# A change to a kernel

A Trainium2 kernel in raw Bass. Each change is traced through the code before it is run; then its result is given, and at the end why.

## The inputs

The reference program's inputs, by name, type and shape:

~~~text
x: float32 [32, 256, 256]
cond_1024: float32 [32, 256]
L0_cond_router_w: float32 [8, 256]
L0_cond_router_t_w: float32 [8, 256]
L0_cond_router_bias: float32 [8]
L0_cond_sw1: float32 [512, 256]
L0_cond_sw3: float32 [512, 256]
L0_cond_sw2: float32 [256, 512]
L0_cond_rw1: float32 [8, 128, 256]
L0_cond_rw2: float32 [8, 256, 128]
L1_cond_Wx: float32 [256, 256]
L1_cond_Wh: float32 [256, 256]
L1_cond_b: float32 [256]
~~~

## The kernel

This version passes the check below.

~~~python
from contextlib import ExitStack
import concourse.bass as bass
from concourse import mybir
F32 = mybir.dt.float32
F32R = mybir.dt.float32r
BF16 = mybir.dt.bfloat16
F16 = mybir.dt.float16
ALU = mybir.AluOpType
ACT = mybir.ActivationFunctionType
AX = mybir.AxisListType
P = 128
BATCH, TIME, DIM = 32, 256, 256
EXPERTS = 8
HIDDEN_SHARED = 512
STEPS = 16
TOK = STEPS * BATCH
CHUNKS = TIME // STEPS
KT = DIM // P
SHARED = HIDDEN_SHARED // P
BLOCKS = SHARED + EXPERTS
TILES = 2 * SHARED + EXPERTS
LAG = 4
EPS = 1e-9
H_SCALE = 2.0 ** 12
W_SCALE = 2.0 ** 13
PRODUCTS = [[0, 1], [0]]
EXPONENT = 0x7F800000
BIAS_ROWS = 96
RING = [0, 1, 2] * 5 + [1]
W1, W3, W2, R1, R2, WX = 0, 1024, 2048, 3072, 5120, 7168
W_COLS = 7680
GROUP = 1024
GROUPS = [(a, min(a + GROUP, W_COLS)) for a in range(0, W_COLS, GROUP)]
WH, COND, RW, RT, RB, RANK = 0, 512, 576, 592, 608, 616
S_COLS = 624
DOWN = {0: [(10, (0, 1), 1)], 1: [(11, (0, 1), 1)],
        4: [(0, (0,), 0)], 5: [(0, (1,), 0)], 6: [(1, (0,), 0)], 7: [(1, (1,), 0)],
        8: [(2, (0, 1), 0)], 9: [(3, (0, 1), 0)],
        **{10 + e: [(4 + e, (0, 1), 0)] for e in range(6)}}
ROUTER_OPS = 27
SCALE_OPS, WH_OPS, B_OPS = 5, 5, 11
LOGIT_OPS = 3
def moe_rnn(nc, x_in, w_in, s_in, b_in, scratch, out):
    with ExitStack() as ctx:
        def sb(name, shape, dt=F32):
            return ctx.enter_context(nc.sbuf_tensor(name, shape, dt))
        def pb(name, shape):
            return ctx.enter_context(nc.psum_tensor(name, shape, F32))
        def sem(name):
            return ctx.enter_context(nc.semaphore(name))
        w_raw = sb("w_raw", [P, W_COLS - 4 * GROUP])
        w_hi = sb("w_hi", [P, W_COLS], F32R)
        w_lo = sb("w_lo", [P, W_COLS], F32R)
        small = sb("small", [P, S_COLS])
        x = [sb(f"x{p}", [P, KT, TOK]) for p in range(2)]
        x_hi = [sb(f"x_hi{p}", [P, KT, TOK], F32R) for p in range(2)]
        x_lo = [sb(f"x_lo{p}", [P, KT, TOK], F32R) for p in range(2)]
        x1 = [sb(f"x1_{p}", [P, KT, TOK]) for p in range(2)]
        x1_hi = sb("x1_hi", [P, KT, TOK], F32R)
        x1_lo = sb("x1_lo", [P, KT, TOK], F32R)
        h = [sb(f"h{p}", [P, KT, TOK]) for p in range(2)]
        h_part = [[sb(f"h_part{n}_{s}", [P, KT, BATCH], F16) for s in range(2)] for n in range(2)]
        wh_part = [sb(f"wh_part{n}", [P, KT * DIM], F16) for n in range(2)]
        row_max = sb("row_max", [P, 1])
        wh_max = sb("wh_max", [P, 1])
        wh_inv = sb("wh_inv", [P, 1])
        x_factor = sb("x_factor", [P, 1])
        tanh_scale = sb("tanh_scale", [P, 1])
        wh_rest = sb("wh_rest", [P, KT * DIM])
        b_raw = sb("b_raw", [BIAS_ROWS, DIM])
        b_part = [sb(f"b_part{n}", [BIAS_ROWS, DIM], BF16) for n in range(3)]
        b_rows = sb("b_rows", [BIAS_ROWS, DIM], BF16)
        ones = sb("ones", [BIAS_ROWS, TOK], BF16)
        gate_bc = [sb(f"gate_bc{p}", [P, EXPERTS, TOK]) for p in range(2)]
        g = [sb(f"g{i}", [P, TOK]) for i in range(2)]
        u = sb("u", [P, TOK])
        hs = [sb(f"hs{i}", [P, TOK]) for i in range(2)]
        hs_hi = [sb(f"hs_hi{i}", [P, TOK], F32R) for i in range(3)]
        hs_lo = [sb(f"hs_lo{i}", [P, TOK], F32R) for i in range(3)]
        rw_pad = sb("rw_pad", [P, KT, P], F32R)
        t_bias = sb("t_bias", [BATCH, EXPERTS])
        route_t = sb("route_t", [BATCH, STEPS, 32])
        logit = sb("logit", [BATCH, STEPS, EXPERTS])
        score = sb("score", [BATCH, STEPS, EXPERTS])
        sel = sb("sel", [BATCH, STEPS, EXPERTS])
        hit = sb("hit", [BATCH, STEPS, EXPERTS])
        first = sb("first", [BATCH, STEPS, EXPERTS])
        second = sb("second", [BATCH, STEPS, EXPERTS])
        top = sb("top", [BATCH, STEPS])
        den = sb("den", [BATCH, STEPS])
        inv = sb("inv", [BATCH, STEPS])
        big = sb("big", [BATCH, STEPS])
        comb = sb("comb", [BATCH, STEPS, 32])
        comb_t = [sb(f"comb_t{p}", [32, TOK]) for p in range(2)]
        gelu_probe = sb("gelu_probe", [BATCH, 1])
        up = [pb(f"up{i}", [P, TOK]) for i in range(3)]
        acc = [pb(f"acc{m}", [P, TOK]) for m in range(KT)]
        rec = pb("rec", [P, KT, TOK])
        route = pb("route", [P, 512])
        small_loaded = sem("small_loaded")
        w_loaded = [sem(f"w_loaded{i}") for i in range(len(GROUPS))]
        x_loaded = [sem(f"x_loaded{p}") for p in range(2)]
        comb_stored = sem("comb_stored")
        gate_loaded = [sem(f"gate_loaded{p}") for p in range(2)]
        out_stored = [sem(f"out_stored{p}") for p in range(2)]
        w_hi_done = sem("w_hi_done")
        w_lo_done = sem("w_lo_done")
        w_rest_done = sem("w_rest_done")
        rw_cleared = sem("rw_cleared")
        rw_hi_done = sem("rw_hi_done")
        rw_lo_done = sem("rw_lo_done")
        comb_cleared = sem("comb_cleared")
        x_hi_done = sem("x_hi_done")
        x_lo_done = sem("x_lo_done")
        t_bias_done = sem("t_bias_done")
        t_bias_copied = sem("t_bias_copied")
        route_done = sem("route_done")
        score_done = sem("score_done")
        router_step = sem("router_step")
        up_done = sem("up_done")
        down_done = sem("down_done")
        act_done = sem("act_done")
        u_done = sem("u_done")
        hs_done = sem("hs_done")
        hi_done = sem("hi_done")
        lo_done = sem("lo_done")
        x1_done = sem("x1_done")
        x1_hi_done = sem("x1_hi_done")
        x1_lo_done = sem("x1_lo_done")
        wx_done = sem("wx_done")
        rec_done = sem("rec_done")
        h_done = sem("h_done")
        part_done = [sem(f"part{n}_done") for n in range(2)]
        b_loaded = sem("b_loaded")
        row_max_done = sem("row_max_done")
        wh_max_done = sem("wh_max_done")
        scale_step = sem("scale_step")
        wx_scaled = sem("wx_scaled")
        wh_step = sem("wh_step")
        b_step = sem("b_step")
        out_done = sem("out_done")
        block = ctx.enter_context(nc.Block())
        def schedule(eng, prologue, body):
            prologue()
            body(0, 0, new=True, one=False, two=False, nxt=True)
            body(1, 1, new=True, one=True, two=False, nxt=True)
            body(2, 0, new=True, one=True, two=True, nxt=True)
            with eng.Fori(1, CHUNKS // 2 - 1) as pair:
                body(pair * 2 + 1, 1, new=True, one=True, two=True, nxt=True)
                body(pair * 2 + 2, 0, new=True, one=True, two=True, nxt=True)
            body(CHUNKS - 1, 1, new=True, one=True, two=True, nxt=False)
            body(CHUNKS, 0, new=False, one=True, two=True, nxt=False)
            body(CHUNKS + 1, 1, new=False, one=False, two=True, nxt=False)
        def steps_of(c, i, one, two):
            if known(c, CHUNKS - 1):
                if i < LAG:
                    return [(2, STEPS - LAG + i)]
                if i < 8:
                    return [(1, i - LAG)]
                r = i - LAG + (i - 7) // 2
                return [(1, r)] if i % 2 else [(1, r), (1, r + 1)]
            if i < LAG:
                return [(2, STEPS - LAG + i)] if two and not known(c, CHUNKS) else []
            return [(1, i - LAG)] if one else []
        def raw(n):
            a, b = GROUPS[n]
            if R1 <= a < WX:
                return gate_bc[1][:, :, :].rearrange("p e n -> p (e n)")[:, a - R1:b - R1]
            return w_raw[:, a:b] if a < R1 else w_raw[:, a - 4 * GROUP:b - 4 * GROUP]
        def known(c, n):
            return isinstance(c, int) and c == n
        def below(c, n):
            return isinstance(c, int) and c < n
        def nth(c, par):
            return c * 8 + (16 - 8 * par)
        @block.sync
        def _(sp):
            def load_x(c, par):
                sp.dma_start(x[par][:, :, :], x_in[bass.ts(c, P), :].rearrange("p (k n) -> p k n", k=KT)
                             ).then_inc(x_loaded[par], 16)
            def load_w(n):
                a, b = GROUPS[n]
                sp.dma_start(raw(n), w_in[:, a:b]).then_inc(w_loaded[n], 16)
            def gates(c, par):
                sp.wait_ge(router_step, c * ROUTER_OPS + ROUTER_OPS)
                if not below(c, 2):
                    sp.wait_ge(gate_loaded[par], nth(c - 2, par))
                rows = scratch[par * EXPERTS:(par + 1) * EXPERTS, :]
                sp.dma_start(rows, comb_t[par][0:EXPERTS, :]).then_inc(comb_stored, 16)
                sp.wait_ge(comb_stored, c * 16 + 16)
                if not below(c, 2):
                    sp.wait_ge(hs_done, c * BLOCKS - BLOCKS)
                if known(c, 1):
                    sp.wait_ge(w_rest_done, 5)
                flat = rows.rearrange("(o e) n -> o (e n)", o=1)
                sp.dma_start(gate_bc[par][:, :, :].rearrange("p e n -> p (e n)"),
                             flat.broadcast_to([P, EXPERTS * TOK])).then_inc(gate_loaded[par], 16)
            def prologue():
                load_x(0, 0)
                load_w(0)
                load_w(1)
                load_x(1, 1)
                for n in range(2, len(GROUPS)):
                    load_w(n)
            def body(c, par, new, one, two, nxt):
                if known(c, 0):
                    gates(0, 0)
                if nxt and not known(c, 0):
                    sp.wait_ge(x1_done, c * KT)
                    load_x(c + 1, 1 - par)
                if two:
                    sp.wait_ge(out_done, c - 1)
                    sp.dma_start(out[bass.ts(c - 2, P), :].rearrange("p (k n) -> p k n", k=KT),
                                 x1[par][:, :, :]).then_inc(out_stored[par], 16)
                if nxt:
                    gates(c + 1, 1 - par)
            schedule(sp, prologue, body)
            for par in range(2):
                sp.wait_ge(out_stored[par], 16 * (CHUNKS // 2))
        @block.tensor
        def _(pe):
            def three(dst, col, hi, lo, start, stop, inc=None):
                wh, wl = w_hi[:, col:col + P], w_lo[:, col:col + P]
                pe.matmul(dst, wh, hi, start=start, stop=False, skip_group_check=True)
                pe.matmul(dst, wh, lo, start=False, stop=False, skip_group_check=True)
                mm = pe.matmul(dst, wl, hi, start=False, stop=stop, skip_group_check=True)
                if inc is not None:
                    mm.then_inc(inc, 1)
            def router(c, par):
                if known(c, 0):
                    pe.wait_ge(rw_lo_done, 1)
                    pe.wait_ge(t_bias_copied, 1)
                else:
                    pe.wait_ge(router_step, c * ROUTER_OPS + (1 - ROUTER_OPS))
                pe.wait_ge(x_lo_done, c + 1)
                for k in range(KT):
                    for part in (x_hi, x_lo):
                        mm = pe.matmul(route[:, :], rw_pad[:, k, :], part[par][:, k, :],
                                       start=(k == 0 and part is x_hi),
                                       stop=(k == KT - 1 and part is x_lo))
                mm.then_inc(route_done, 1)
            def recur(q, r):
                cols = slice(r * BATCH, (r + 1) * BATCH)
                if known(q, 0) and r == 0:
                    pe.wait_ge(wh_step, 1)
                    for m in range(KT):
                        for k in range(KT):
                            mm = pe.matmul(rec[:, m, cols],
                                           small[:, WH + k * DIM + m * P:WH + k * DIM + (m + 1) * P],
                                           small[:, COND + k * BATCH:COND + (k + 1) * BATCH],
                                           start=False, stop=(k == KT - 1), skip_group_check=True)
                    mm.then_inc(rec_done, 1)
                    return
                if known(q, 0) and r == 1:
                    pe.wait_ge(wh_step, WH_OPS)
                for n in range(2):
                    pe.wait_ge(part_done[n], q * STEPS + r)
                    for m in range(KT):
                        for k in range(KT):
                            for w in PRODUCTS[n]:
                                mm = pe.matmul(rec[:, m, cols],
                                               wh_part[w][:, k * DIM + m * P:k * DIM + (m + 1) * P],
                                               h_part[n][(r - 1) % 2][:, k, :], start=False,
                                               stop=(n == 1 and k == KT - 1 and w == PRODUCTS[1][-1]),
                                               skip_group_check=True)
                mm.then_inc(rec_done, 1)
            def input_part(q):
                if known(q, 0):
                    pe.wait_ge(b_step, B_OPS)
                else:
                    pe.wait_ge(h_done, q * STEPS)
                for m in range(KT):
                    pe.matmul(rec[:, m, :], b_rows[:, m * P:(m + 1) * P], ones[:, :],
                              start=True, stop=False, skip_group_check=True)
                for k in range(KT):
                    pe.wait_ge(x1_lo_done, q * KT + (k + 1))
                    for m in range(KT):
                        last = k == KT - 1 and m == KT - 1
                        three(rec[:, m, :], WX + k * DIM + m * P, x1_hi[:, k, :], x1_lo[:, k, :],
                              False, False, wx_done if last else None)
            def up_waits(c, i):
                back, prev = 0, i - 1
                while RING[prev % TILES] != RING[i]:
                    prev -= 1
                if prev < 0:
                    back, prev = 1, prev + TILES
                if not (known(c, 0) and back):
                    if prev >= 2 * SHARED:
                        pe.wait_ge(act_done, c * BLOCKS + (prev - SHARED + 1 - back * BLOCKS))
                    elif prev % 2:
                        pe.wait_ge(hs_done, c * BLOCKS + (prev // 2 + 1 - back * BLOCKS))
                    else:
                        pe.wait_ge(u_done, c * SHARED + (prev // 2 + 1 - back * SHARED))
                if i == 0:
                    pe.wait_ge(x_lo_done, c + 1)
                if known(c, 0):
                    if i < 2:
                        pe.wait_ge(w_lo_done, i + 1)
                    if i in (8, 12):
                        pe.wait_ge(w_rest_done, i // 4)
            def up_tile(c, i, par, ks):
                if ks[0] == 0:
                    up_waits(c, i)
                for k in ks:
                    if i < 2 * SHARED:
                        col = (W3 if i % 2 else W1) + k * HIDDEN_SHARED + (i // 2) * P
                    else:
                        col = R1 + (i - 2 * SHARED) * DIM + k * P
                    three(up[RING[i]][:, :], col, x_hi[par][:, k, :], x_lo[par][:, k, :],
                          k == 0, k == KT - 1, up_done if k == KT - 1 else None)
            def down(c, b, ms):
                if ms[0] == 0:
                    pe.wait_ge(lo_done, c * BLOCKS + (b + 1))
                    if b == 0 and not known(c, 0):
                        pe.wait_ge(x1_done, c * KT)
                    if known(c, 0) and b in (0, 4, 8):
                        pe.wait_ge(w_rest_done, {0: 1, 4: 4, 8: 5}[b])
                for m in ms:
                    col = (W2 + b * DIM if b < SHARED else R2 + (b - SHARED) * DIM) + m * P
                    three(acc[m][:, :], col, hs_hi[b % 3][:, :], hs_lo[b % 3][:, :],
                          b == 0, b == BLOCKS - 1, down_done if m == KT - 1 else None)
            def prologue():
                pe.wait_ge(small_loaded, 16)
                for k in range(KT):
                    mm = pe.matmul(route[0:BATCH, 0:EXPERTS],
                                   small[:, COND + k * BATCH:COND + (k + 1) * BATCH],
                                   small[:, RT + k * EXPERTS:RT + (k + 1) * EXPERTS],
                                   start=(k == 0), stop=(k == KT - 1))
                mm.then_inc(t_bias_done, 1)
                router(0, 0)
            def body(c, par, new, one, two, nxt):
                for i in range(STEPS):
                    steps = steps_of(c, i, one, two)
                    for back, r in steps[:1]:
                        recur(c - back, r)
                    if new and i == 3:
                        up_tile(c, 3, par, (1,))
                    elif new:
                        up_tile(c, i, par, (0, 1))
                    if new and i == 2:
                        up_tile(c, 3, par, (0,))
                    for back, r in steps[1:]:
                        recur(c - back, r)
                    if i == LAG + 2 and nxt:
                        router(c + 1, 1 - par)
                    for b, ms, back in DOWN.get(i, []):
                        if back and one:
                            down(c - 1, b, ms)
                        if not back and new:
                            down(c, b, ms)
                    if i == LAG - 1 and one:
                        if known(c, 1):
                            pe.wait_ge(w_rest_done, 6)
                        input_part(c - 1)
            schedule(pe, prologue, body)
        @block.scalar
        def _(act):
            def split_w(n):
                a, b = GROUPS[n]
                act.wait_ge(w_loaded[n], 16)
                if n == len(GROUPS) - 1:
                    act.wait_ge(wx_scaled, 1)
                act.copy(w_hi[:, a:b], raw(n)).then_inc(w_hi_done, 1)
            def split_x(c, par):
                act.wait_ge(x_loaded[par], nth(c, par))
                if not below(c, 2):
                    act.wait_ge(up_done, c * TILES - TILES)
                act.copy(x_hi[par][:, :, :], x[par][:, :, :]).then_inc(x_hi_done, 1)
            def squash(c, b):
                tile = 2 * b if b < SHARED else b + SHARED
                act.wait_ge(up_done, c * TILES + (tile + 1))
                if not (known(c, 0) and b < 2):
                    act.wait_ge(hs_done, c * BLOCKS + (b - 1))
                if b < SHARED:
                    ins = act.activation(g[b % 2][:, :], up[RING[tile]][:, :], ACT.Tanh, scale=0.5)
                else:
                    ins = act.activation(g[b % 2][:, :], up[RING[tile]][:, :], ACT.Gelu)
                ins.then_inc(act_done, 1)
            def high(c, b):
                act.wait_ge(hs_done, c * BLOCKS + (b + 1))
                if not (known(c, 0) and b < 3):
                    act.wait_ge(down_done, c * BLOCKS + (b - 2))
                act.copy(hs_hi[b % 3][:, :], hs[b % 2][:, :]).then_inc(hi_done, 1)
            def recur(q, r, par):
                if r == 0 and not below(q, 2):
                    act.wait_ge(out_done, q - 1)
                act.wait_ge(rec_done, q * STEPS + (r + 1))
                if known(q, 0) and r == 0:
                    act.wait_ge(scale_step, SCALE_OPS)
                cols = slice(r * BATCH, (r + 1) * BATCH)
                act.activation(h[par][:, :, cols], rec[:, :, cols], ACT.Tanh, scale=tanh_scale[:, :]
                               ).then_inc(h_done, 1)
            def sigmoid(c):
                act.wait_ge(router_step, c * ROUTER_OPS + LOGIT_OPS)
                act.activation(score[:, :, :], logit[:, :, :], ACT.Sigmoid).then_inc(score_done, 1)
            def load_gelu(c):
                act.wait_ge(score_done, c + 1)
                act.activation(gelu_probe[:, :], score[:, 0, 0:1], ACT.Gelu)
            def prologue():
                act.dma_start(small[:, :], s_in[:, :]).then_inc(small_loaded, 16)
                act.dma_start(b_raw[:, :], b_in.broadcast_to([BIAS_ROWS, DIM])).then_inc(b_loaded, 16)
                act.wait_ge(rw_cleared, 1)
                act.wait_ge(small_loaded, 16)
                act.copy(rw_pad[:, :, 0:EXPERTS],
                         small[:, RW:RW + KT * EXPERTS].rearrange("p (k e) -> p k e", k=KT)
                         ).then_inc(rw_hi_done, 1)
                split_x(0, 0)
                split_w(0)
                split_w(1)
                sigmoid(0)
            def body(c, par, new, one, two, nxt):
                for i in range(STEPS):
                    if i == 0 and one:
                        squash(c - 1, BLOCKS - 1)
                    if new and i in (1, 3, 5, 7):
                        squash(c, i // 2)
                    if new and i > 8:
                        squash(c, SHARED + i - 9)
                    steps = steps_of(c, i, one, two)
                    for back, r in steps[:1]:
                        recur(c - back, r, par if back == 2 else 1 - par)
                    if i == 0 and one:
                        high(c - 1, BLOCKS - 1)
                    if i == 2 and one:
                        for k in range(KT):
                            act.wait_ge(x1_done, c * KT - KT + (k + 1))
                            if not known(c, 1):
                                act.wait_ge(wx_done, c - 1)
                            act.copy(x1_hi[:, k, :], x1[1 - par][:, k, :]).then_inc(x1_hi_done, 1)
                    if new and i in (3, 4, 6, 8):
                        high(c, {3: 0, 4: 1, 6: 2, 8: 3}[i])
                    if new and i > 8:
                        high(c, SHARED + i - 9)
                    for back, r in steps[1:]:
                        recur(c - back, r, par if back == 2 else 1 - par)
                    if i == 4 and nxt:
                        split_x(c + 1, 1 - par)
                    if known(c, 0):
                        if i in (0, 2, 3, 5, 6, 14):
                            split_w({0: 2, 2: 3, 3: 4, 5: 5, 6: 6, 14: 7}[i])
                    if i == 7 and nxt:
                        sigmoid(c + 1)
                    if i == 8 and nxt:
                        load_gelu(c + 1)
            schedule(act, prologue, body)
        @block.gpsimd
        def _(pool):
            pool.memset(rw_pad[:, :, :].bitcast(F32), 0.0).then_inc(rw_cleared, 1)
            pool.memset(comb[:, :, :], 0.0).then_inc(comb_cleared, 1)
            pool.memset(b_rows[:, :], 0.0).then_inc(b_step, 1)
            pool.memset(ones[:, :], 1.0).then_inc(b_step, 1)
            def low_w(n):
                a, b = GROUPS[n]
                pool.wait_ge(w_hi_done, n + 1)
                pool.tensor_tensor(w_lo[:, a:b], raw(n), w_hi[:, a:b].bitcast(F32), ALU.subtract
                                   ).then_inc(w_rest_done, 1)
            low_w(2)
            pool.wait_ge(row_max_done, 1)
            nc.gpsimd.partition_all_reduce(wh_max[:, :], row_max[:, :], P, bass.bass_isa.ReduceOp.max
                                           ).then_inc(wh_max_done, 1)
            for n in range(3, len(GROUPS) - 1):
                low_w(n)
            pool.wait_ge(scale_step, SCALE_OPS)
            pool.wait_ge(w_loaded[-1], 16)
            pool.tensor_scalar(raw(len(GROUPS) - 1), raw(len(GROUPS) - 1), x_factor[:, :], None, ALU.mult
                               ).then_inc(wx_scaled, 1)
            wh = small[:, WH:WH + KT * DIM]
            pool.tensor_scalar(wh, wh, x_factor[:, :], None, ALU.mult).then_inc(wh_step, 1)
            pool.wait_ge(b_loaded, 16)
            pool.tensor_scalar(b_raw[:, :], b_raw[:, :], x_factor[0:BIAS_ROWS, :], None, ALU.mult
                               ).then_inc(b_step, 1)
            pool.wait_ge(wh_step, 1)
            pool.tensor_scalar(wh_rest[:, :], wh, 1.0 / H_SCALE, None, ALU.mult).then_inc(wh_step, 1)
            pool.wait_ge(wh_step, 2)
            pool.tensor_copy(wh_part[0][:, :], wh_rest[:, :]).then_inc(wh_step, 1)
            pool.wait_ge(wh_step, 3)
            pool.tensor_tensor(wh_rest[:, :], wh_rest[:, :], wh_part[0][:, :], ALU.subtract
                               ).then_inc(wh_step, 1)
            pool.wait_ge(wh_step, 4)
            pool.tensor_copy(wh_part[1][:, :], wh_rest[:, :]).then_inc(wh_step, 1)
            for n in range(3):
                pool.wait_ge(b_step, 3 + 2 * n)
                pool.tensor_copy(b_part[n][:, :], b_raw[:, :]).then_inc(b_step, 1)
                if n < 2:
                    pool.wait_ge(b_step, 4 + 2 * n)
                    pool.tensor_tensor(b_raw[:, :], b_raw[:, :], b_part[n][:, :], ALU.subtract
                                       ).then_inc(b_step, 1)
            pool.wait_ge(b_step, 8)
            for n in range(3):
                if n:
                    pool.wait_ge(b_step, 8 + n)
                pool.tensor_copy(b_rows[32 * n:32 * n + 1, :], b_part[n][32 * n:32 * n + 1, :]
                                 ).then_inc(b_step, 1)
            pool.wait_ge(b_step, B_OPS)
            low_w(len(GROUPS) - 1)
        @block.vector
        def _(dve):
            def low_w(n):
                a, b = GROUPS[n]
                dve.wait_ge(w_hi_done, n + 1)
                dve.tensor_tensor(w_lo[:, a:b], raw(n), w_hi[:, a:b].bitcast(F32), ALU.subtract
                                  ).then_inc(w_lo_done, 1)
            def low_x(c, par):
                dve.wait_ge(x_hi_done, c + 1)
                dve.tensor_tensor(x_lo[par][:, :, :], x[par][:, :, :], x_hi[par][:, :, :].bitcast(F32),
                                  ALU.subtract).then_inc(x_lo_done, 1)
            def half_silu(c, j):
                dve.wait_ge(act_done, c * BLOCKS + (j + 1))
                if j:
                    dve.wait_ge(hs_done, c * BLOCKS + j)
                dve.scalar_tensor_tensor(out=u[:, :], in0=g[j % 2][:, :], scalar=1.0,
                                         in1=up[RING[2 * j]][:, :], op0=ALU.add, op1=ALU.mult
                                         ).then_inc(u_done, 1)
            def shared_product(c, j):
                dve.wait_ge(u_done, c * SHARED + (j + 1))
                dve.wait_ge(up_done, c * TILES + (2 * j + 2))
                dve.scalar_tensor_tensor(out=hs[j % 2][:, :], in0=u[:, :], scalar=0.5,
                                         in1=up[RING[2 * j + 1]][:, :], op0=ALU.mult, op1=ALU.mult
                                         ).then_inc(hs_done, 1)
            def routed_product(c, e, par):
                b = SHARED + e
                if e == 0:
                    dve.wait_ge(gate_loaded[par], nth(c, par))
                dve.wait_ge(act_done, c * BLOCKS + (b + 1))
                dve.tensor_tensor(hs[b % 2][:, :], g[b % 2][:, :], gate_bc[par][:, e, :], ALU.mult
                                  ).then_inc(hs_done, 1)
            def low(c, b):
                dve.wait_ge(hi_done, c * BLOCKS + (b + 1))
                dve.tensor_tensor(hs_lo[b % 3][:, :], hs[b % 2][:, :], hs_hi[b % 3][:, :].bitcast(F32),
                                  ALU.subtract).then_inc(lo_done, 1)
            def each(a):
                return a.rearrange("p (t o) -> p t o", o=1).broadcast_to([BATCH, STEPS, EXPERTS])
            def per_expert(a):
                return a.rearrange("p (o e) -> p o e", o=1).broadcast_to([BATCH, STEPS, EXPERTS])
            def logits(c):
                base = c * ROUTER_OPS
                dve.wait_ge(route_done, c + 1)
                if known(c, 0):
                    dve.wait_ge(t_bias_copied, 1)
                dve.transpose(route_t[:, :, :].rearrange("p s r -> p (s r)"), route[0:32, :]
                              ).then_inc(router_step, 1)
                dve.wait_ge(router_step, base + 1)
                dve.tensor_tensor(logit[:, :, :], route_t[:, :, 0:EXPERTS],
                                  route_t[:, :, EXPERTS:2 * EXPERTS], ALU.add).then_inc(router_step, 1)
                dve.wait_ge(router_step, base + 2)
                dve.tensor_tensor(logit[:, :, :], logit[:, :, :], per_expert(t_bias[:, :]), ALU.add
                                  ).then_inc(router_step, 1)
            def selection(c):
                dve.wait_ge(score_done, c + 1)
                dve.tensor_tensor(sel[:, :, :], score[:, :, :],
                                  per_expert(small[0:BATCH, RB:RB + EXPERTS]), ALU.add
                                  ).then_inc(router_step, 1)
            def reach(c, n):
                base = c * ROUTER_OPS + n
                dve.wait_ge(router_step, base)
                dve.tensor_reduce(top[:, :], sel[:, :, :], AX.X, ALU.max).then_inc(router_step, 1)
                dve.wait_ge(router_step, base + 1)
                dve.tensor_tensor(hit[:, :, :], sel[:, :, :], each(top[:, :]), ALU.is_equal
                                  ).then_inc(router_step, 1)
                dve.wait_ge(router_step, base + 2)
                dve.tensor_tensor(hit[:, :, :], hit[:, :, :],
                                  per_expert(small[0:BATCH, RANK:RANK + EXPERTS]), ALU.mult
                                  ).then_inc(router_step, 1)
            def lowest(c, n, one):
                base = c * ROUTER_OPS + n
                dve.wait_ge(router_step, base)
                dve.tensor_reduce(top[:, :], hit[:, :, :], AX.X, ALU.max).then_inc(router_step, 1)
                dve.wait_ge(router_step, base + 1)
                dve.tensor_tensor(one[:, :, :], hit[:, :, :], each(top[:, :]), ALU.is_equal
                                  ).then_inc(router_step, 1)
            def strike_first(c):
                dve.wait_ge(router_step, c * ROUTER_OPS + 9)
                dve.scalar_tensor_tensor(out=sel[:, :, :], in0=first[:, :, :], scalar=-3.0e38,
                                         in1=sel[:, :, :], op0=ALU.mult, op1=ALU.add
                                         ).then_inc(router_step, 1)
            def picked_sum(c):
                base = c * ROUTER_OPS
                dve.wait_ge(router_step, base + 15)
                dve.tensor_tensor(second[:, :, :], first[:, :, :], second[:, :, :], ALU.add
                                  ).then_inc(router_step, 1)
                dve.wait_ge(router_step, base + 16)
                if known(c, 0):
                    dve.wait_ge(comb_cleared, 1)
                dve.tensor_tensor(comb[:, :, 0:EXPERTS], second[:, :, :], score[:, :, :], ALU.mult
                                  ).then_inc(router_step, 1)
                dve.wait_ge(router_step, base + 17)
                dve.tensor_reduce(den[:, :], comb[:, :, 0:EXPERTS], AX.X, ALU.add
                                  ).then_inc(router_step, 1)
                dve.wait_ge(router_step, base + 18)
                dve.tensor_scalar(inv[:, :], den[:, :], EPS, None, ALU.add).then_inc(router_step, 1)
                dve.tensor_scalar(big[:, :], den[:, :], EPS, None, ALU.is_gt).then_inc(router_step, 1)
            def factors(c):
                base = c * ROUTER_OPS
                dve.wait_ge(router_step, base + 19)
                dve.reciprocal(inv[:, :], inv[:, :]).then_inc(router_step, 1)
                dve.wait_ge(router_step, base + 21)
                dve.tensor_tensor(inv[:, :], inv[:, :], big[:, :], ALU.mult).then_inc(router_step, 1)
                dve.tensor_scalar(big[:, :], big[:, :], -0.5, 0.5, ALU.mult, ALU.add
                                  ).then_inc(router_step, 1)
            def combine(c, par):
                base = c * ROUTER_OPS
                dve.wait_ge(router_step, base + 23)
                dve.tensor_tensor(comb[:, :, 0:EXPERTS], comb[:, :, 0:EXPERTS], each(inv[:, :]), ALU.mult
                                  ).then_inc(router_step, 1)
                dve.tensor_tensor(second[:, :, :], second[:, :, :], each(big[:, :]), ALU.mult
                                  ).then_inc(router_step, 1)
                dve.wait_ge(router_step, base + 25)
                dve.tensor_tensor(comb[:, :, 0:EXPERTS], comb[:, :, 0:EXPERTS], second[:, :, :], ALU.add
                                  ).then_inc(router_step, 1)
                dve.wait_ge(router_step, base + 26)
                if not below(c, 2):
                    dve.wait_ge(comb_stored, c * 16 - 16)
                dve.transpose(comb_t[par][:, :], comb[:, :, :].rearrange("p t e -> p (t e)")
                              ).then_inc(router_step, 1)
            def routing(c, par, piece):
                if piece == 0:
                    selection(c)
                    reach(c, 4)
                if piece == 1:
                    lowest(c, 7, first)
                    strike_first(c)
                if piece == 2:
                    reach(c, 10)
                if piece == 3:
                    lowest(c, 13, second)
                if piece == 4:
                    picked_sum(c)
                if piece == 5:
                    factors(c)
                if piece == 6:
                    combine(c, par)
            def residual(c, par, m):
                if m == 0:
                    dve.wait_ge(down_done, c * BLOCKS + BLOCKS)
                    if not below(c, 2):
                        dve.wait_ge(out_stored[par], nth(c - 2, par))
                dve.scalar_tensor_tensor(out=x1[par][:, m, :], in0=acc[m][:, :], scalar=1.0 / 3.0,
                                         in1=x[par][:, m, :], op0=ALU.mult, op1=ALU.add
                                         ).then_inc(x1_done, 1)
            def low_x1(c, par, k):
                dve.wait_ge(x1_hi_done, c * KT + (k + 1))
                dve.tensor_tensor(x1_lo[:, k, :], x1[par][:, k, :], x1_hi[:, k, :].bitcast(F32),
                                  ALU.subtract).then_inc(x1_lo_done, 1)
            def output(c, par):
                dve.wait_ge(h_done, c * STEPS + STEPS)
                dve.tensor_tensor(x1[par][:, :, :], x1[par][:, :, :], h[par][:, :, :], ALU.add
                                  ).then_inc(out_done, 1)
            def split_h(q, r, par):
                if not (known(q, CHUNKS - 1) and r == STEPS - 1):
                    cols = slice(r * BATCH, (r + 1) * BATCH)
                    parts = [h_part[n][r % 2][:, :, :] for n in range(2)]
                    dve.wait_ge(h_done, q * STEPS + (r + 1))
                    dve.tensor_scalar(parts[0], h[par][:, :, cols], H_SCALE, None, ALU.mult
                                      ).then_inc(part_done[0], 1)
                    dve.wait_ge(part_done[0], q * STEPS + (r + 1))
                    dve.scalar_tensor_tensor(out=parts[1], in0=h[par][:, :, cols], scalar=H_SCALE,
                                             in1=parts[0], op0=ALU.mult, op1=ALU.subtract
                                             ).then_inc(part_done[1], 1)
            def factors_of_wh():
                i32 = mybir.dt.int32
                dve.wait_ge(wh_max_done, 1)
                dve.tensor_scalar(wh_max[:, :], wh_max[:, :], 2.0 ** -30, 2.0 ** 90, ALU.max, ALU.min
                                  ).then_inc(scale_step, 1)
                dve.wait_ge(scale_step, 1)
                dve.tensor_scalar(wh_max[:, :].bitcast(i32), wh_max[:, :].bitcast(i32), EXPONENT, None,
                                  ALU.bitwise_and).then_inc(scale_step, 1)
                dve.wait_ge(scale_step, 2)
                dve.tensor_scalar(wh_inv[:, :].bitcast(i32), wh_max[:, :].bitcast(i32), -1.0,
                                  float(254 << 23), ALU.mult, ALU.add).then_inc(scale_step, 1)
                dve.tensor_scalar(tanh_scale[:, :], wh_max[:, :], 1.0 / (H_SCALE * W_SCALE), None,
                                  ALU.mult).then_inc(scale_step, 1)
                dve.wait_ge(scale_step, 3)
                dve.tensor_scalar(x_factor[:, :], wh_inv[:, :], H_SCALE * W_SCALE, None, ALU.mult
                                  ).then_inc(scale_step, 1)
            def prologue():
                dve.wait_ge(t_bias_done, 1)
                dve.tensor_copy(t_bias[:, :], route[0:BATCH, 0:EXPERTS]).then_inc(t_bias_copied, 1)
                dve.wait_ge(rw_hi_done, 1)
                dve.tensor_tensor(rw_pad[:, :, EXPERTS:2 * EXPERTS],
                                  small[:, RW:RW + KT * EXPERTS].rearrange("p (k e) -> p k e", k=KT),
                                  rw_pad[:, :, 0:EXPERTS].bitcast(F32), ALU.subtract
                                  ).then_inc(rw_lo_done, 1)
                low_x(0, 0)
                low_w(0)
                logits(0)
                low_w(1)
                routing(0, 0, 0)
                dve.tensor_reduce(row_max[:, :], small[:, WH:WH + KT * DIM], AX.X, ALU.max,
                                  apply_absolute_value=True).then_inc(row_max_done, 1)
            def body(c, par, new, one, two, nxt):
                for i in range(STEPS):
                    steps = steps_of(c, i, one, two)
                    if i == 0 and one:
                        routed_product(c - 1, EXPERTS - 1, 1 - par)
                    if i == 2 and one:
                        residual(c - 1, 1 - par, 0)
                    if i > 8 and new:
                        routed_product(c, i - 9, par)
                    for back, r in steps[:1]:
                        split_h(c - back, r, par if back == 2 else 1 - par)
                    if i == 0 and one:
                        low(c - 1, BLOCKS - 1)
                    if i == 2 and one:
                        residual(c - 1, 1 - par, 1)
                        low_x1(c - 1, 1 - par, 0)
                        low_x1(c - 1, 1 - par, 1)
                    if i in (2, 4, 6, 8) and new:
                        shared_product(c, i // 2 - 1)
                    if i in (1, 3, 5, 7) and new:
                        half_silu(c, i // 2)
                    if i in (3, 4, 6, 8) and new:
                        low(c, {3: 0, 4: 1, 6: 2, 8: 3}[i])
                    if i > 8 and new:
                        low(c, SHARED + i - 9)
                    for back, r in steps[1:]:
                        split_h(c - back, r, par if back == 2 else 1 - par)
                    if i == 3 and two:
                        output(c - 2, par)
                    if i == 4 and nxt:
                        low_x(c + 1, 1 - par)
                    if known(c, 0):
                        for piece in {1: (1,), 2: (2, 3), 3: (4,), 4: (5, 6)}.get(i, ()):
                            routing(0, 0, piece)
                        if i == 8:
                            factors_of_wh()
                    if i == 6 and nxt:
                        logits(c + 1)
                    if i >= 8 and i < 15 and nxt:
                        routing(c + 1, 1 - par, i - 8)
            schedule(dve, prologue, body)
def kernel(x, cond_1024, L0_cond_router_w, L0_cond_router_t_w, L0_cond_router_bias, L0_cond_sw1,
           L0_cond_sw3, L0_cond_sw2, L0_cond_rw1, L0_cond_rw2, L1_cond_Wx, L1_cond_Wh, L1_cond_b):
    import numpy as np
    import concourse.bacc as bacc
    from concourse.bass_utils import run_bass_kernel_spmd
    def rows(a):
        a = np.asarray(a).reshape(KT, P, -1)
        return a.transpose(1, 0, 2).reshape(P, -1)
    def cols(a):
        return rows(np.asarray(a).T)
    x_np = np.asarray(x).reshape(BATCH, CHUNKS, STEPS, KT, P).transpose(1, 4, 3, 2, 0)
    x_np = np.ascontiguousarray(x_np).reshape(CHUNKS * P, KT * TOK)
    sw2, rw1, rw2 = np.asarray(L0_cond_sw2), np.asarray(L0_cond_rw1), np.asarray(L0_cond_rw2)
    w_np = np.concatenate([
        cols(L0_cond_sw1), cols(L0_cond_sw3),
        sw2.T.reshape(SHARED, P, DIM).transpose(1, 0, 2).reshape(P, -1),
        rw1.reshape(EXPERTS, P, KT, P).transpose(3, 0, 2, 1).reshape(P, -1),
        rw2.transpose(2, 0, 1).reshape(P, -1),
        rows(L1_cond_Wx)], axis=1)
    bias = np.broadcast_to(np.asarray(L0_cond_router_bias)[None, :], (P, EXPERTS))
    rank = np.broadcast_to(np.arange(EXPERTS, 0, -1, dtype=np.float32)[None, :], (P, EXPERTS))
    s_np = np.concatenate([rows(L1_cond_Wh), cols(cond_1024), cols(L0_cond_router_w), cols(L0_cond_router_t_w),
                           bias, rank], axis=1)
    nc = bacc.Bacc("TRN2", target_bir_lowering=False, num_devices=1)
    arrays = {"x_in": x_np, "w_in": np.ascontiguousarray(w_np), "s_in": np.ascontiguousarray(s_np),
              "b_in": np.asarray(L1_cond_b).reshape(1, DIM)}
    ins = [nc.dram_tensor(n, a.shape, F32, kind="ExternalInput").ap() for n, a in arrays.items()]
    scratch = nc.dram_tensor("scratch", (2 * EXPERTS, TOK), F32, kind="Internal").ap()
    out = nc.dram_tensor("out", (CHUNKS * P, KT * TOK), F32, kind="ExternalOutput").ap()
    moe_rnn(nc, *ins, scratch, out)
    got = run_bass_kernel_spmd(nc, [arrays], core_ids=[0]).results[0]["out"]
    got = got.reshape(CHUNKS, P, KT, STEPS, BATCH).transpose(4, 0, 3, 2, 1)
    return np.ascontiguousarray(got).reshape(BATCH, TIME, DIM)
~~~

## The check

Each version is built for the chip and then run in the instruction-level simulator with its race detector on. The run must end, and the outputs must be finite and agree with the reference within bounds. A version can fail by a data race, a semaphore race, a deadlock, NaN or inf, wrong values, a read of memory that it has not written, or a refusal by the build. The simulator fills memory that was never written with NaN and refuses most reads of bytes that still belong to an earlier tile.

## Change 1, to the kernel above

~~~diff
--- before.py
+++ after.py
@@ -38,6 +38,7 @@
         8: [(2, (0, 1), 0)], 9: [(3, (0, 1), 0)],
         **{10 + e: [(4 + e, (0, 1), 0)] for e in range(6)}}
 ROUTER_OPS = 27
+FIRST_GATES = 2
 SCALE_OPS, WH_OPS, B_OPS = 5, 5, 11
 LOGIT_OPS = 3
 def moe_rnn(nc, x_in, w_in, s_in, b_in, scratch, out):
@@ -61,6 +62,7 @@
         h = [sb(f"h{p}", [P, KT, TOK]) for p in range(2)]
         h_part = [[sb(f"h_part{n}_{s}", [P, KT, BATCH], F16) for s in range(2)] for n in range(2)]
         wh_part = [sb(f"wh_part{n}", [P, KT * DIM], F16) for n in range(2)]
+        zero = sb("zero", [P, 1])
         row_max = sb("row_max", [P, 1])
         wh_max = sb("wh_max", [P, 1])
         wh_inv = sb("wh_inv", [P, 1])
@@ -102,6 +104,7 @@
         x_loaded = [sem(f"x_loaded{p}") for p in range(2)]
         comb_stored = sem("comb_stored")
         gate_loaded = [sem(f"gate_loaded{p}") for p in range(2)]
+        first_gates_loaded = sem("first_gates_loaded")
         out_stored = [sem(f"out_stored{p}") for p in range(2)]
         w_hi_done = sem("w_hi_done")
         w_lo_done = sem("w_lo_done")
@@ -109,6 +112,7 @@
         rw_cleared = sem("rw_cleared")
         rw_hi_done = sem("rw_hi_done")
         rw_lo_done = sem("rw_lo_done")
+        zero_set = sem("zero_set")
         comb_cleared = sem("comb_cleared")
         x_hi_done = sem("x_hi_done")
         x_lo_done = sem("x_lo_done")
@@ -193,8 +197,13 @@
                 if known(c, 1):
                     sp.wait_ge(w_rest_done, 5)
                 flat = rows.rearrange("(o e) n -> o (e n)", o=1)
-                sp.dma_start(gate_bc[par][:, :, :].rearrange("p e n -> p (e n)"),
-                             flat.broadcast_to([P, EXPERTS * TOK])).then_inc(gate_loaded[par], 16)
+                into = gate_bc[par][:, :, :].rearrange("p e n -> p (e n)")
+                early = FIRST_GATES * TOK if known(c, 0) else 0
+                if early:
+                    sp.dma_start(into[:, 0:early], flat[:, 0:early].broadcast_to([P, early])
+                                 ).then_inc(first_gates_loaded, 16)
+                sp.dma_start(into[:, early:], flat[:, early:].broadcast_to([P, EXPERTS * TOK - early])
+                             ).then_inc(gate_loaded[par], 16)
             def prologue():
                 load_x(0, 0)
                 load_w(0)
@@ -363,8 +372,6 @@
                 act.copy(w_hi[:, a:b], raw(n)).then_inc(w_hi_done, 1)
             def split_x(c, par):
                 act.wait_ge(x_loaded[par], nth(c, par))
-                if not below(c, 2):
-                    act.wait_ge(up_done, c * TILES - TILES)
                 act.copy(x_hi[par][:, :, :], x[par][:, :, :]).then_inc(x_hi_done, 1)
             def squash(c, b):
                 tile = 2 * b if b < SHARED else b + SHARED
@@ -399,6 +406,8 @@
             def prologue():
                 act.dma_start(small[:, :], s_in[:, :]).then_inc(small_loaded, 16)
                 act.dma_start(b_raw[:, :], b_in.broadcast_to([BIAS_ROWS, DIM])).then_inc(b_loaded, 16)
+                act.wait_ge(zero_set, 1)
+                act.activation(gelu_probe[:, :], zero[0:BATCH, :], ACT.Gelu)
                 act.wait_ge(rw_cleared, 1)
                 act.wait_ge(small_loaded, 16)
                 act.copy(rw_pad[:, :, 0:EXPERTS],
@@ -433,8 +442,8 @@
                         high(c, SHARED + i - 9)
                     for back, r in steps[1:]:
                         recur(c - back, r, par if back == 2 else 1 - par)
-                    if i == 4 and nxt:
-                        split_x(c + 1, 1 - par)
+                    if i == 4 and known(c, 0):
+                        split_x(1, 1)
                     if known(c, 0):
                         if i in (0, 2, 3, 5, 6, 14):
                             split_w({0: 2, 2: 3, 3: 4, 5: 5, 6: 6, 14: 7}[i])
@@ -447,6 +456,7 @@
         def _(pool):
             pool.memset(rw_pad[:, :, :].bitcast(F32), 0.0).then_inc(rw_cleared, 1)
             pool.memset(comb[:, :, :], 0.0).then_inc(comb_cleared, 1)
+            pool.memset(zero[:, :], 0.0).then_inc(zero_set, 1)
             pool.memset(b_rows[:, :], 0.0).then_inc(b_step, 1)
             pool.memset(ones[:, :], 1.0).then_inc(b_step, 1)
             def low_w(n):
@@ -454,45 +464,60 @@
                 pool.wait_ge(w_hi_done, n + 1)
                 pool.tensor_tensor(w_lo[:, a:b], raw(n), w_hi[:, a:b].bitcast(F32), ALU.subtract
                                    ).then_inc(w_rest_done, 1)
-            low_w(2)
-            pool.wait_ge(row_max_done, 1)
-            nc.gpsimd.partition_all_reduce(wh_max[:, :], row_max[:, :], P, bass.bass_isa.ReduceOp.max
-                                           ).then_inc(wh_max_done, 1)
-            for n in range(3, len(GROUPS) - 1):
-                low_w(n)
-            pool.wait_ge(scale_step, SCALE_OPS)
-            pool.wait_ge(w_loaded[-1], 16)
-            pool.tensor_scalar(raw(len(GROUPS) - 1), raw(len(GROUPS) - 1), x_factor[:, :], None, ALU.mult
-                               ).then_inc(wx_scaled, 1)
-            wh = small[:, WH:WH + KT * DIM]
-            pool.tensor_scalar(wh, wh, x_factor[:, :], None, ALU.mult).then_inc(wh_step, 1)
-            pool.wait_ge(b_loaded, 16)
-            pool.tensor_scalar(b_raw[:, :], b_raw[:, :], x_factor[0:BIAS_ROWS, :], None, ALU.mult
-                               ).then_inc(b_step, 1)
-            pool.wait_ge(wh_step, 1)
-            pool.tensor_scalar(wh_rest[:, :], wh, 1.0 / H_SCALE, None, ALU.mult).then_inc(wh_step, 1)
-            pool.wait_ge(wh_step, 2)
-            pool.tensor_copy(wh_part[0][:, :], wh_rest[:, :]).then_inc(wh_step, 1)
-            pool.wait_ge(wh_step, 3)
-            pool.tensor_tensor(wh_rest[:, :], wh_rest[:, :], wh_part[0][:, :], ALU.subtract
-                               ).then_inc(wh_step, 1)
-            pool.wait_ge(wh_step, 4)
-            pool.tensor_copy(wh_part[1][:, :], wh_rest[:, :]).then_inc(wh_step, 1)
-            for n in range(3):
-                pool.wait_ge(b_step, 3 + 2 * n)
-                pool.tensor_copy(b_part[n][:, :], b_raw[:, :]).then_inc(b_step, 1)
-                if n < 2:
-                    pool.wait_ge(b_step, 4 + 2 * n)
-                    pool.tensor_tensor(b_raw[:, :], b_raw[:, :], b_part[n][:, :], ALU.subtract
-                                       ).then_inc(b_step, 1)
-            pool.wait_ge(b_step, 8)
-            for n in range(3):
-                if n:
-                    pool.wait_ge(b_step, 8 + n)
-                pool.tensor_copy(b_rows[32 * n:32 * n + 1, :], b_part[n][32 * n:32 * n + 1, :]
-                                 ).then_inc(b_step, 1)
-            pool.wait_ge(b_step, B_OPS)
-            low_w(len(GROUPS) - 1)
+            zeros = zero[:, :].rearrange("p (k n) -> p k n", k=1).broadcast_to([P, KT, TOK])
+            def split_x(c, par):
+                pool.wait_ge(x_loaded[par], nth(c, par))
+                pool.wait_ge(up_done, c * TILES - TILES)
+                pool.tensor_tensor(x_hi[par][:, :, :], x[par][:, :, :], zeros, ALU.add
+                                   ).then_inc(x_hi_done, 1)
+                pool.wait_ge(x_hi_done, c + 1)
+                pool.tensor_tensor(x_lo[par][:, :, :], x[par][:, :, :], x_hi[par][:, :, :].bitcast(F32),
+                                   ALU.subtract).then_inc(x_lo_done, 1)
+            def prologue():
+                pool.wait_ge(zero_set, 1)
+                low_w(2)
+                pool.wait_ge(row_max_done, 1)
+                nc.gpsimd.partition_all_reduce(wh_max[:, :], row_max[:, :], P, bass.bass_isa.ReduceOp.max
+                                               ).then_inc(wh_max_done, 1)
+                for n in range(3, len(GROUPS) - 1):
+                    low_w(n)
+                pool.wait_ge(scale_step, SCALE_OPS)
+                pool.wait_ge(w_loaded[-1], 16)
+                pool.tensor_scalar(raw(len(GROUPS) - 1), raw(len(GROUPS) - 1), x_factor[:, :], None, ALU.mult
+                                   ).then_inc(wx_scaled, 1)
+                wh = small[:, WH:WH + KT * DIM]
+                pool.tensor_scalar(wh, wh, x_factor[:, :], None, ALU.mult).then_inc(wh_step, 1)
+                pool.wait_ge(b_loaded, 16)
+                pool.tensor_scalar(b_raw[:, :], b_raw[:, :], x_factor[0:BIAS_ROWS, :], None, ALU.mult
+                                   ).then_inc(b_step, 1)
+                pool.wait_ge(wh_step, 1)
+                pool.tensor_scalar(wh_rest[:, :], wh, 1.0 / H_SCALE, None, ALU.mult).then_inc(wh_step, 1)
+                pool.wait_ge(wh_step, 2)
+                pool.tensor_copy(wh_part[0][:, :], wh_rest[:, :]).then_inc(wh_step, 1)
+                pool.wait_ge(wh_step, 3)
+                pool.tensor_tensor(wh_rest[:, :], wh_rest[:, :], wh_part[0][:, :], ALU.subtract
+                                   ).then_inc(wh_step, 1)
+                pool.wait_ge(wh_step, 4)
+                pool.tensor_copy(wh_part[1][:, :], wh_rest[:, :]).then_inc(wh_step, 1)
+                for n in range(3):
+                    pool.wait_ge(b_step, 3 + 2 * n)
+                    pool.tensor_copy(b_part[n][:, :], b_raw[:, :]).then_inc(b_step, 1)
+                    if n < 2:
+                        pool.wait_ge(b_step, 4 + 2 * n)
+                        pool.tensor_tensor(b_raw[:, :], b_raw[:, :], b_part[n][:, :], ALU.subtract
+                                           ).then_inc(b_step, 1)
+                pool.wait_ge(b_step, 8)
+                for n in range(3):
+                    if n:
+                        pool.wait_ge(b_step, 8 + n)
+                    pool.tensor_copy(b_rows[32 * n:32 * n + 1, :], b_part[n][32 * n:32 * n + 1, :]
+                                     ).then_inc(b_step, 1)
+                pool.wait_ge(b_step, B_OPS)
+                low_w(len(GROUPS) - 1)
+            def body(c, par, new, one, two, nxt):
+                if nxt and not known(c, 0):
+                    split_x(c + 1, 1 - par)
+            schedule(pool, prologue, body)
         @block.vector
         def _(dve):
             def low_w(n):
@@ -519,7 +544,9 @@
                                          ).then_inc(hs_done, 1)
             def routed_product(c, e, par):
                 b = SHARED + e
-                if e == 0:
+                if known(c, 0) and e == 0:
+                    dve.wait_ge(first_gates_loaded, 16)
+                if e == (FIRST_GATES if known(c, 0) else 0):
                     dve.wait_ge(gate_loaded[par], nth(c, par))
                 dve.wait_ge(act_done, c * BLOCKS + (b + 1))
                 dve.tensor_tensor(hs[b % 2][:, :], g[b % 2][:, :], gate_bc[par][:, e, :], ALU.mult
@@ -716,8 +743,8 @@
                         split_h(c - back, r, par if back == 2 else 1 - par)
                     if i == 3 and two:
                         output(c - 2, par)
-                    if i == 4 and nxt:
-                        low_x(c + 1, 1 - par)
+                    if i == 4 and known(c, 0):
+                        low_x(1, 1)
                     if known(c, 0):
                         for piece in {1: (1,), 2: (2, 3), 3: (4,), 4: (5, 6)}.get(i, ()):
                             routing(0, 0, piece)
~~~

### Trace

1. The hunks, in diff order.
 - `FIRST_GATES = 2` is a Python constant.
 - `zero = sb("zero", [P, 1])` is a new SBUF tensor of 4 bytes per partition.
 - New semaphores: `first_gates_loaded`, `zero_set`.
 - `gates`: for c = 0 the broadcast into `gate_bc[0]` becomes two DMAs (columns 0:1024 and 1024:4096).
 - ACT `split_x` loses its `up_done` wait; the ACT prologue gains a Gelu on `zero`; ACT calls `split_x` in its bodies only for chunk 1.
 - Pool gains a memset of `zero`, its old straight code becomes `prologue`, a `split_x` writes `x_hi` and `x_lo`, and the engine now runs `schedule`.
 - DVE `routed_product` waits on the new semaphore for chunk 0; `low_x` runs only for chunks 0 and 1.

2. Space. Large tensors in bytes per partition: weights 14336 + 61440 = 75776; `small` 2496; seven groups of 8192 (`x`, `x_hi`, `x_lo`, `x1`, the two `x1` parts together, `h`) need a count: x, x_hi, x_lo, x1, x1_hi with x1_lo, and h make six groups, 49152.
 The recurrence and bias tensors take 512 + 2048 + 2048 + 1024 + 1536 + 512 + 1024 = 8704. Gates take 32768, the FFN ring 22528, and router tensors 12288. The sum is 203712, plus a few hundred bytes of narrow tensors. The Trainium skill (SBUF) gives about 208 KiB usable, 212992 bytes. One more narrow tensor fits.

3. `zero`. Who writes it first? `pool.memset(zero[:, :], 0.0).then_inc(zero_set, 1)`. ACT reads after `act.wait_ge(zero_set, 1)`; Pool reads after `pool.wait_ge(zero_set, 1)` at the head of its prologue. The memset has nothing before it that waits, so ACT cannot hang there. `gelu_probe` is then written by ACT twice or more, always on ACT's FIFO queue and with no reader.

4. Split gate load. `flat[:, 0:1024]` covers experts 0 and 1, and `into[:, 1024:]` covers 2 to 7. Both DMAs follow the `comb_stored` wait at 16. DVE at c = 0, e = 0 waits `first_gates_loaded` 16; at e = 2 it waits `gate_loaded[0]` at nth(0, 0) = 16. For c = 1, `known(c, 0)` is false, so e = 0 waits `gate_loaded[1]` at 8 + 8 = 16. Expert 7 of chunk 0 runs in body 1 with c - 1 = 0, after e = 2 on the same queue. Each DMA has its own semaphore, so no partial counts mix.

5. Can the scratch rows be overwritten while the early DMA still reads them? `gates(2)` waits `gate_loaded[0]` 16. It also waits `router_step` at 2·27 + 27 = 81. Those increments are DVE's in body 1, after DVE passed `first_gates_loaded` 16 in body 0 at i = 9. The store is therefore ordered after the early read, and the same chain plus `hs_done` 12 orders the rewrite of `gate_bc[0]`.

6. Which chunks does each engine split? ACT does 0 (prologue) and 1 (body 0, i = 4). Pool's body calls `split_x(c + 1, 1 - par)` for c = 1, 2, then the loop pair = 1..6 gives c = 3..14, so chunks 2..15. Bodies 15, 16, 17 have `nxt=False`. Every chunk is split once. DVE's `low_x` does 0 and 1, with Pool doing the rest, so `x_lo_done` reaches 16 as before.

7. Counts on Pool. For chunk 2, par 0: `x_loaded[0]` ≥ 2·8 + 16 = 32, the second load into that buffer; `up_done` ≥ 16. For chunk 3, par 1: 24 + 8 = 32 and 32. For chunk 15: 120 + 8 = 128, the eighth odd load, and 224. `up_done` 16 means every up tile of chunk 0 has finished, the last reader of `x_hi[0]` and `x_lo[0]`; the router matmuls of chunk 0 come before on PE, whose matmuls complete in program order. The removed ACT wait is not needed for chunks 0 and 1, whose buffers are fresh.

8. Do two engines' increments of one semaphore race? `x_hi_done` gets 1 and 2 from ACT, then 3 from Pool. Pool's prologue ends with `low_w(7)`, which waits `w_hi_done` 8; ACT issues that copy at i = 14, after `split_x(1, 1)` at i = 4 on a FIFO queue. So 3 cannot come before 2. `x_lo_done` 2 comes from DVE at i = 4 of body 0, and Pool passes `scale_step` 5, which DVE issues at i = 8. DVE's own wait for `x_hi_done` 2 lies before that too, so Pool's 3 cannot meet it. From 3 on, only Pool increments either one.

9. Same-engine hazard on Pool: the second operation reads `x_hi`, which the first wrote. `pool.wait_ge(x_hi_done, c + 1)` stands between them; for chunk 2 that is 3, Pool's own increment. The skill's warning that Pool instructions are no barrier between cores is met by this wait. PE waits only on `x_lo_done`, which implies `x_hi` landed.

10. Do the removed per-chunk `low_x` and `split_x` take an ordering that others leaned on? DVE `residual` reads `x[par]`, formerly known loaded through `x_hi_done`. It now waits `down_done`, which follows PE's up tiles, which follow `x_lo_done` from Pool, which follows `x_loaded`. In reverse, `load_x(c + 1)` overwrites the buffer that Pool read for chunk c - 1; it waits `x1_done` c·2, and the same chain puts both Pool reads earlier. Both directions hold.

11. Deadlock. In body 1 PE's `router(2)` at i = 6 needs `x_lo_done` 3. Pool needs `x_loaded[0]` 32, so `x1_done` 2 from DVE at i = 2, so `down_done` 12 from PE at i = 1, all earlier. Pool's prologue needs ACT and DVE work of their prologues and body 0 only, and ACT's last `split_w(7)` needs `wx_scaled`, which Pool gives before `low_w(7)`. No cycle appears in a loop trip either, where c = 7 needs `up_done` 112, chunk 6's tiles.

12. Legality and values. `zeros` is [P, 1, 1] broadcast to [P, 2, 512] with zero steps, read from SBUF; no PSUM operand reaches Pool. The output is F32R, as in Pool's `low_w`. Adding 0.0 leaves the value, and the write as F32R gives the high part; the low part is the remainder against whatever was written. The Trainium skill does not say how Pool rounds F32R, which is the one value risk.

13. Weighing: no fault has been found. The riskiest new access is the scratch store of `gates(2)` against the early DMA, closed by `sp.wait_ge(router_step, c * ROUTER_OPS + ROUTER_OPS)`; next is Pool's rewrite of `x_hi`, closed by `pool.wait_ge(up_done, c * TILES - TILES)`. The forecast is a pass.

Verdict before the run: it passes the check (chance of passing: 86 in 100).

### Result

The version passed the check.

## Why change 1 passed

A near version failed with a data race:

~~~text
RaceCondition: Single-core race (core 0)
WRITE(rw_pad) without proper synchronization with prior op READ(rw_pad) which is Activation instruction #3, but this WRITE is only synchronized with Activation instructions through #0.
Prior Instruction I-3061 : ACT Activation wait:S[rw_cleared]>=1 out=[dt.float32@gelu_probe_set:[[1, 32], [1, 1]]] in=[dt.float32@rw_pad_set:[[256, 32], [1, 1]], 0, 1, 0] func=ActivationFunctionType.Gelu 
Current Instruction I-3063 : ACT TensorCopy wait:S[small_loaded]>=16 out=[dt.float32r@rw_pad_set:[[256, 128], [128, 2], [1, 8]]] in=[dt.float32@small_set+576:[[624, 128], [1, 16]]]  update:S[rw_hi_done]++1
~~~

From that version to this one:

~~~diff
--- before.py
+++ after.py
@@ -407,6 +407,7 @@
                 act.dma_start(small[:, :], s_in[:, :]).then_inc(small_loaded, 16)
                 act.dma_start(b_raw[:, :], b_in.broadcast_to([BIAS_ROWS, DIM])).then_inc(b_loaded, 16)
+                act.wait_ge(zero_set, 1)
+                act.activation(gelu_probe[:, :], zero[0:BATCH, :], ACT.Gelu)
                 act.wait_ge(rw_cleared, 1)
-                act.activation(gelu_probe[:, :], rw_pad[0:BATCH, 0, 0:1].bitcast(F32), ACT.Gelu)
                 act.wait_ge(small_loaded, 16)
                 act.copy(rw_pad[:, :, 0:EXPERTS],
~~~

The near version differs only in the early Gelu of the ACT prologue: in what it reads and in the wait before it. There it read `rw_pad[0:BATCH, 0, 0:1].bitcast(F32)`, and two instructions later `act.copy(rw_pad[:, :, 0:EXPERTS], ...)` wrote the same bytes. Between them stands only `act.wait_ge(small_loaded, 16)`, a DMA's semaphore, which the Gelu does not raise. The message says so: the write of I-3063 "is only synchronized with Activation instructions through #0", while the read of I-3061 is "Activation instruction #3". The checker therefore does not accept issue order on ACT as ordering the Gelu's read before the later write of `act.copy`; that comes from the message.

The passing version reads `zero[0:BATCH, :]`. `zero` is written once, by `pool.memset(zero[:, :], 0.0).then_inc(zero_set, 1)`, and `act.wait_ge(zero_set, 1)` orders that write before the Gelu. No later instruction writes `zero`, so the Gelu's read leaves nothing to order.

The larger move, Pool's rewrite of `x_hi` and `x_lo`, is kept right by `pool.wait_ge(up_done, c * TILES - TILES)`, and the read of the new `x_hi` by `pool.wait_ge(x_hi_done, c + 1)`. No run shown tests removing either line.

On a chip. No chip run of this version is shown, and a pass in the simulator leaves that open.

The trace in hindsight. The forecast was right. Step 3 covers the place where the near version broke: it names the writer of `zero` and both waits, though it does not say that nothing writes `zero` later, which is the decisive fact. Steps 6 to 9 settle the move to Pool: chunks 2 to 15, `up_done` 16 for chunk 2 and 224 for chunk 15, and `x_hi_done` 3 as Pool's own increment all recount.

Step 2 recounts, after it corrects its own "seven groups" to six: 75776 + 2496 + 49152 + 8704 + 32768 + 22528 + 12288 = 203712, where 12288 is `rw_pad`, `route_t`, the six [BATCH, STEPS, EXPERTS] tensors, `comb` and `comb_t`, and the narrow tensors add 316. Step 3 leans on ACT's FIFO queue for the repeated writes of `gelu_probe`, an order that the message does not accept for `rw_pad`; `act.wait_ge(score_done, c + 1)` in `load_gelu` stands between those writes. The build's acceptance settles space. The pass also settles step 12's rounding doubt, in the simulator.

To carry over. When an added warm-up instruction borrows an existing buffer as input, check whether a later instruction, even on the same engine, rewrites those bytes with no wait on the read; a constant written once and waited for leaves no such pair.
